# A change to a kernel

A Trainium2 kernel in raw Bass. Each change is traced through the code before it is run; then its result is given, and at the end why.

## The kernel

This version passes the check below. Parts that the changes do not touch are left out, as marked.

~~~python
from contextlib import ExitStack
import concourse.bass as bass
from concourse import mybir
FP32 = mybir.dt.float32
# ... lines 5 to 10 stand in the diff
P = 128
TILES = 8
SLOTS = 5
RING = 3
WIN = 72
SLIM = 40
SLIM_ROUNDS = 19
FAR = 2.0 ** 50
NEG = -1e30
SLOPE = 0.2
EPS = 1e-5
CB = 4
BOOKED = 5
# ... lines 24 to 29 stand in the diff
    GE = P * TILES
    GROUPS = -(-E // GE)
    ROUNDS = (GROUPS - 1) // SLOTS
    LAST = GROUPS - 1
    LAST_E = E - LAST * GE
    LAST_T = next(t for t in range(1, TILES + 1) if LAST_E % t == 0 and LAST_E // t <= P)
    assert LAST == ROUNDS * SLOTS and LAST_T == TILES // 2
    D1 = D + 1
    D2 = D + 2
    CN = CB * P
    CHUNKS = -(-N // CN)
    LAST_N = N - (CHUNKS - 1) * CN
    assert LAST_N <= P and CHUNKS % RING == 1
    FULL = N // P
    NP = CHUNKS * CN
    assert NP >= N + WIN
# ... lines 46 to 49 left out
    assert SLIM_G <= TG <= P and 1 < SLIM_ROUNDS < ROUNDS and EVEN < TG - 1
# ... lines 51 to 57 left out
    LAST_P = (N - FULL * P) // 16 * 16
    assert 0 < LAST_P < N - FULL * P
# ... lines 60 to 62 left out
    MAXW = -(-(N - 1) // SLIM)
    BITS = N.bit_length()
    ctx = ExitStack()
    with ctx:
        def sb(name, shape, dt=FP32):
            return ctx.enter_context(nc.sbuf_tensor(name, shape, dt))
        def sem(name):
            return ctx.enter_context(nc.semaphore(name))
        def sems(name, n):
# ... lines 72 to 77 stand in the diff
        acc = sb("acc", [D1, NP])
        x1 = sb("x1", [P, NP // P, D2])
        src_i = sb("src_i", [P, SLOTS, TILES], INT32)
        src_last = sb("src_last", [P, LAST_T], INT32)
        src_next = sb("src_next", [P, SLOTS, TILES], INT32)
        dst_i = sb("dst_i", [P, SLOTS, TILES], INT32)
        rows = sb("rows", [P, SLOTS, TILES * D2])
        attr = sb("attr", [P, SLOTS, TILES * D])
# ... lines 86 to 93 left out
        drop = sb("drop", [D1, WIN])
        fade = sb("fade", [D1, SLOTS, WIN])
        fade_x = sb("fade_x", [D1, WIN])
        onehot_x = sb("onehot_x", [P, TILES * WIN])
        no_node = sb("no_node", [P, TILES], INT32)
# ... lines 99 to 102 left out
        w0x = sb("w0x", [D1, D1])
# ... lines 104 to 110 left out
        w_prex = sb("w_prex", [D1, D])
# ... lines 112 to 119 left out
        rows_next = hot[:, :, :, :].rearrange("p s i e -> p (s i e)").bitcast(FP32)[:, 0:SLOTS * TILES * D2]\
            .rearrange("p (u e) -> p u e", u=SLOTS)
        rowu = sb("rowu", [P, RING, CB * D])
        colw = sb("colw", [D1, 1, CN])
        colv = sb("colv", [D1, 1, CN])
        rowt = sb("rowt", [P, 1, CB * D])
        den = sb("den", [P, 1, CB])
        rden = sb("rden", [P, 1, CB])
        bst = sb("bst", [P, CB, 6])
        mv = sb("mv", [P, 1, 2 * CB])
        var = sb("var", [P, 2, CB])
# ... lines 131 to 136 stand in the diff
        high = sb("high", [TG, 2])
        steps_i = sb("steps_i", [TG, 2, MAXW], INT32)
        more = sb("more", [TG, 2, MAXW])
        extra = sb("extra", [TG, 2])
        line = sb("line", [1, 2, GROUPS])
        upto = sb("upto", [1, GROUPS])
        run = sb("run", [1, GROUPS])
        win_tab = sb("win_tab", [1, 3, GROUPS + 1], INT32)
        group_no = sb("group_no", [TG, 2], INT32)
        chunk_end = sb("chunk_end", [TG, MCHUNKS], INT32)
# ... lines 147 to 149 left out
        ready = onehot[0:1, :, :].rearrange("p s n -> p (s n)")[:, 0:ROUNDS * MCHUNKS]\
            .rearrange("p (r c) -> p r c", c=MCHUNKS)
        ready_n = sb("ready_n", [1, ROUNDS + 2])
        due_tab = sb("due_tab", [1, ROUNDS + 1], INT32)
# ... lines 154 to 158 left out
        key_i = sb("key_i", [P, NB], INT32)
# ... lines 160 to 167 left out
        src_all = node[:, at_src:at_src16].bitcast(INT32)
# ... lines 169 to 174 left out
        assert AT_SCORE < CHUNKS - 1
        parts = [(0, 1), (1, 2), (2, 4), (4, 6), (6, 8), (8, CHUNKS - 1)]
        s_x = sems("s_x", len(parts) + 1)
        s_w0 = sem("s_w0")
        s_last = sem("s_last")
        s_w = sem("s_w")
        s_dsts = sem("s_dsts")
        s_const = sem("s_const")
# ... lines 183 to 185 left out
        s_line = sem("s_line")
        s_begun = sem("s_begun")
        s_since = sem("s_since")
        s_tab0 = sem("s_tab0")
# ... lines 190 to 193 left out
        a_st = sem("a_st")
# ... lines 195 to 225 left out
        class Edge:
            def __init__(self, n):
                self.src = sems(f"e{n}_src", SLOTS)
                self.dst = sems(f"e{n}_dst", SLOTS)
                self.attr = sems(f"e{n}_attr", SLOTS)
                self.rows = sems(f"e{n}_rows", SLOTS)
                self.free = sem(f"e{n}_free")
# ... lines 233 to 235 left out
        class Top:
            def __init__(self, n):
# ... lines 238 to 244 left out
                self.given = sem(f"{n}_given")
# ... lines 246 to 261 left out
        e0, e1 = Edge(0), Edge(1)
        t0, tx = Top("t0"), Top("tx")
        x0_acc, x1_acc = sem("x0_acc"), sem("x1_acc")
        x0_v, x1_v = sem("x0_v"), sem("x1_v")
        e0_far = sem("e0_far")
        e0_part = sem("e0_part")
# ... lines 268 to 273 stand in the diff
        def p_slope(w, n=TILES):
            return pair[:, 0:n // (TILES // 2), 0:TILES // 2 * w].rearrange("p h (j n) -> p h j n", n=w)
        p_node, p_node2 = bank[6], bank[7]
        p_half, p_half2, p_half3 = (bank[6], bank[7]), (bank[5], bank[2]), (bank[0], bank[1])
        p_line = bank[7][0:1, 0:2 * GROUPS]
        p_begun = bank[7][0:2 * MCHUNKS, 2 * GROUPS:2 * GROUPS + TG]
# ... lines 280 to 285 left out
        def place0(u, it):
            return rows_next[:, u, :] if second(it) else rows[:, u, :]
        def rows0(u, it):
            return place0(u, it).rearrange("p (j d) -> p j d", j=TILES)
        def rows1(u):
            return rows[:, u, 0:TILES * D].rearrange("p (j d) -> p j d", j=TILES)
        def tiles_of(g):
            return LAST_T if g is LAST else TILES
# ... lines 294 to 305 left out
        def first(it):
            return isinstance(it, int) and it == 0
        def second(it):
            return isinstance(it, int) and it == 1
        def x_here(eng, c):
            for i, (a, b) in enumerate(parts):
                if a <= c < b:
                    eng.wait_ge(s_x[i], 16)
            if c == CHUNKS - 1:
                eng.wait_ge(s_x[-1], 16)
        def groups(eng, body, after_round=None, alone=0):
            def one(it, w, then):
                for u in range(SLOTS):
                    body(it * SLOTS + u, it, u, (w,) * (SLOTS - u) + (then,) * (u + 1))
                if after_round:
                    after_round(it)
            for it in range(alone):
                one(it, SLIM, SLIM)
            with eng.Fori(alone, SLIM_ROUNDS - 1) as it:
                one(it, SLIM, SLIM)
            one(SLIM_ROUNDS - 1, SLIM, WIN)
            with eng.Fori(SLIM_ROUNDS, ROUNDS - 1) as it:
                one(it, WIN, WIN)
            one(ROUNDS - 1, WIN, WIN)
            return body(LAST, ROUNDS, 0, (WIN,))
        def named(it, u, ws):
            return f"{u}_{ws[0]}_{isinstance(it, int)}_{it is ROUNDS}_{first(it)}_{second(it)}"
        due_regs = {}
        def due_chunks(eng, k):
            return eng.value_load(due_tab[0:1, bass.ds(k, 1)], min_val=0, max_val=(MCHUNKS + 1) * DUE)
        def due(eng, k, body, packed=None):
            if packed is None:
                packed = due_chunks(eng, k)
            with eng.If((packed & (DUE - 1)) > 0):
                if eng not in due_regs:
                    due_regs[eng] = eng.alloc_register("due"), eng.alloc_register("chunk")
                n_reg, chunk_reg = due_regs[eng]
                eng.reg_alu(n_reg, packed, DUE - 1, ALU.bitwise_and)
                eng.reg_alu(chunk_reg, packed, DUE.bit_length() - 1, ALU.logical_shift_right)
                with eng.Fori(0, eng.snap(n_reg, min_val=0, max_val=MCHUNKS)):
                    body(eng.snap(chunk_reg, min_val=0, max_val=MCHUNKS - 1))
                    eng.reg_add(chunk_reg, chunk_reg, 1)
        def rest(eng, body, last, packed=None):
            due(eng, ROUNDS, body, packed)
            last(MCHUNKS)
        def cols(half):
            return slice(half[0] * P, half[1] * P)
        def nodes(c, blocks):
            return bass.ds(c * MN, blocks * P)
        def every_chunk(*stages):
            for t in range(-max(lead for lead, _ in stages), CHUNKS):
                for lead, body in stages:
# ... lines 358 to 365 stand in the diff
            if u >= BOOKED:
                return 16 * (it + 1)
            return 32 * ROUNDS if it is ROUNDS else 32 * it + 16
        def gathered1(it, u):
            if u >= BOOKED:
                return 16 * TILES * (it + 1)
            if it is ROUNDS:
                return 16 * ((TILES - 1) * (ROUNDS - 1) + TILES + LAST_T)
            return 16 * ((TILES - 1) * it + TILES)
        def fetching(it):
            return it is not ROUNDS and it is not ROUNDS - 1
# ... lines 377 to 380 left out
        class Steps:
            def __init__(self, eng, s, base, most):
                self.eng, self.s, self.base, self.n, self.most = eng, s, base, 0, most
# ... lines 384 to 387 left out
            def wait(self, n=None):
                self.eng.wait_ge(self.s, self.base + (n or self.n))
# ... lines 390 to 396 left out
        def _(sp):
            def indices(to, of, u, landed):
                sp.dma_start(to[:, u, :], of[u * GE:(u + 1) * GE].rearrange("(p j) -> p j", j=TILES)).then_inc(landed, 16)
            indices(src_i, src, 0, e0.src[0])
            sp.dma_start(w0x[0:D, 0:D], w0).then_inc(s_w0, 16)
            sp.dma_start(att[:, 0:1], att_src.rearrange("(d a) -> d a", a=1)).then_inc(s_w0, 16)
            sp.dma_start(att[:, 1:2], att_dst.rearrange("(d a) -> d a", a=1)).then_inc(s_w0, 16)
            for i, (a, b) in enumerate(parts[:-1]):
                if i == 3:
                    for u in range(1, SLOTS):
                        indices(src_i, src, u, e0.src[u])
                sp.dma_start(x1[:, a * CB:b * CB, 0:D], x[a * CN:b * CN, :].rearrange("(b p) d -> p b d", p=P))\
                    .then_inc(s_x[i], 16)
            sp.wait_ge(s_fill, 1)
            sp.dma_start(x1[0:LAST_N, (CHUNKS - 1) * CB, 0:D], x[(CHUNKS - 1) * CN:N, :]).then_inc(s_x[-1], 16)
# ... lines 412 to 420 stand in the diff
            sp.dma_start(w1s[:, :], w1).then_inc(s_w, 16)
            sp.dma_start(w2s[:, :], w2).then_inc(s_w, 16)
            sp.dma_start(b1s[:, :], b1.rearrange("(d a) -> d a", a=1)).then_inc(s_w, 16)
            sp.dma_start(b2s[:, :], b2.rearrange("(d a) -> d a", a=1)).then_inc(s_w, 16)
            sp.dma_start(w0x[D:D1, 0:D], bias0.rearrange("(a d) -> a d", a=1)).then_inc(s_w, 16)
# ... lines 426 to 431 stand in the diff
                    sp.wait_ge(a_row, c + 1)
                    sp.dma_start(table0[bass.ds(c * CN, CN), :].rearrange("(b p) d -> p b d", p=P),
                                 x1[:, bass.ds(c * CB, CB), :]).then_inc(a_st, 16)
                sp.wait_ge(a_row, CHUNKS)
                sp.dma_start(table0[(CHUNKS - 1) * CN:N, :], x1[0:LAST_N, (CHUNKS - 1) * CB, :]).then_inc(a_st, 16)
            def load_edges(e, attrs):
                def body(g, it, u, ws):
                    n, t = (LAST_E, LAST_T) if g is LAST else (GE, TILES)
                    m = n // t
                    sp.wait_ge(e.free, g + 1)
                    if first(it) and not attrs:
                        return
                    if g is LAST:
                        sp.dma_start(dst_i[:, u, :], no_node[:, :]).then_inc(e.pad, 16)
                        sp.wait_ge(e.pad, 16)
                    elif attrs or not second(it):
                        sp.dma_start(src_i[0:m, u, 0:t], src[bass.ds(g * GE, n)].rearrange("(p j) -> p j", j=t))\
                            .then_inc(e.src[u], 16)
                    sp.dma_start(dst_i[0:m, u, 0:t], dst[bass.ds(g * GE, n)].rearrange("(p j) -> p j", j=t))\
                        .then_inc(e.dst[u], 16)
                    if attrs:
                        sp.dma_start(attr[0:m, u, 0:t * D],
# ... lines 454 to 459 stand in the diff
                sp.dma_start(src_i[:, u, 0:TILES - 1], src[bass.ds(g * GE, cut)].rearrange("(p j) -> p j", j=TILES - 1))\
                    .then_inc(e1.src[u], 16)
                sp.dma_start(dst_i[:, u, 0:TILES - 1], dst[bass.ds(g * GE, cut)].rearrange("(p j) -> p j", j=TILES - 1))\
                    .then_inc(e1.dst[u], 16)
                sp.dma_start(dst_i[:, u, TILES - 1:TILES], dst[bass.ds(g * GE + cut, P)].rearrange("(p j) -> p j", j=1))\
                    .then_inc(e1.dst[u], 16)
                sp.dma_start(attr[:, u, 0:(TILES - 1) * D],
                             edge_attr[bass.ds(g * GE, cut), :].rearrange("(p j) d -> p (j d)", j=TILES - 1))\
                    .then_inc(e1.attr[u], 16)
                sp.dma_start(attr[:, u, (TILES - 1) * D:TILES * D], edge_attr[bass.ds(g * GE + cut, P), :])\
                    .then_inc(e1.attr[u], 16)
            def load_booked_src(it):
                sp.wait_ge(g_src16, it + 1)
                for k in range(BOOKED):
                    at = ((it + (it is not ROUNDS - 1)) * SLOTS + k) * GE + P * (TILES - 1)
                    sp.dma_start(src_all[:, k * P:(k + 1) * P],
                                 src[bass.ds(at, P)].rearrange("(p e) -> p e", p=1).broadcast_to([P, P]))\
# ... lines 477 to 480 left out
            def store_end(dram, stored):
                for a, b in ((0, LAST_P), (LAST_P, N - FULL * P)):
                    sp.dma_start(dram[FULL * P + a:FULL * P + b, :], by_block(rowt[:, 0, :])[a:b, REST_B - 1, :])\
                        .then_inc(stored, 16)
            def load_table(c):
# ... lines 486 to 490 left out
                if full < b:
                    sp.dma_start(h32[0:N - FULL * P, FULL, :], table1[FULL * P:N, :]).then_inc(landed, 16)
            plain = load_edges(e1, True)
            def load1(g, it, u, ws):
                if booked(it, u):
                    load_booked(g, u)
                else:
                    plain(g, it, u, ws)
                if u == 0 and it is not ROUNDS and not first(it):
                    load_booked_src(it)
                if first(it) and u == SLOTS - 2:
# ... lines 502 to 504 left out
                    store_end(table1, m_st)
                    load_booked_src(it)
                if first(it) and u == SLOTS - 1:
                    sp.wait_ge(h_zero, 1)
                    sp.wait_ge(m_st, STORED)
# ... lines 510 to 516 stand in the diff
            store_half(out, f_st)
            sp.wait_ge(f_o, MCHUNKS + 2)
            store_end(out, f_st)
        @block.gpsimd
        def _(pool):
            pool.memset(ident[:, :], 0.0).then_inc(s_const, 1)
            pool.wait_ge(s_const, 1)
            pool.affine_select(out=ident[:, :], in_=ident[:, :], compare_op=ALU.not_equal, fill=1.0,
                               base=0, pattern=[[-1, P]], channel_multiplier=1).then_inc(s_const, 1)
            pool.iota(group_no[:, :], pattern=[[SLIM_G, 2]], base=1, channel_multiplier=1)
            pool.iota(chunk_end[:, :], pattern=[[MN, MCHUNKS]], base=MN, channel_multiplier=0)
            pool.iota(steps_i[:, 0, :], pattern=[[SLIM, MAXW]], base=SLIM, channel_multiplier=0)
            pool.iota(steps_i[:, 1, :], pattern=[[WIN, MAXW]], base=WIN, channel_multiplier=0).then_inc(s_const, 1)
            pool.iota(key_i[:, :], pattern=[[P, NB]], base=0, channel_multiplier=1)
            pool.iota(iota[:, 0:CN], pattern=[[1, CN]], base=0, channel_multiplier=0).then_inc(s_const, 1)
            pool.wait_ge(s_const, 4)
# ... lines 533 to 539 stand in the diff
                                                    bass.IndirectOffsetOnAxis(ap=src_last[:, j:j + 1], axis=0))\
                                .then_inc(e.rows[u], 16)
                        return
                    pool.wait_ge(e.src[u], 16 * (it + 1))
                    pool.sem_inc(g_go, 1)
                    if e is e0 and first(it):
                        for j in range(TILES):
                            pool.indirect_dma_start(rows0(u, it)[:, j, 0:D], None, x,
                                                    bass.IndirectOffsetOnAxis(ap=src_i[:, u, j:j + 1], axis=0))\
                                .then_inc(e.rows[u], 16)
                        if u == SLOTS - 1:
                            pool.wait_ge(a_st, 16 * CHUNKS)
                            pool.wait_ge(a_peak, CHUNKS + RING)
# ... lines 553 to 564 stand in the diff
                return body
            groups(pool, gather(e0, table0, D2), alone=2)
            pool.wait_ge(m_st, STORED)
            groups(pool, gather(e1, table1, D), alone=1)
        @block.scalar
        def _(act):
            for k, n in ((0, TG), (1, TG - 1)):
                for a, b in ((0, EVEN), (EVEN, n)):
                    act.dma_start(dsts[a:b, k, :],
                                  dst[(k * SLIM_G + a) * GE:(k * SLIM_G + b) * GE].rearrange("(p e) -> p e", e=GE))\
                        .then_inc(s_dsts, 16)
            tail = E - LAST * GE
            rep = 64
            assert (GE - tail) % rep == 0 and tail >= rep
            act.dma_start(dsts[TG - 1:TG, 1, 0:tail], dst[LAST * GE:E].rearrange("(p e) -> p e", p=1))\
                .then_inc(s_dsts, 16)
            act.dma_start(dsts[TG - 1:TG, 1, tail:GE].rearrange("p (a b) -> p a b", b=rep),
                          dst[E - rep:E].rearrange("(p a b) -> p a b", p=1, a=1)
                          .broadcast_to([1, (GE - tail) // rep, rep])).then_inc(s_dsts, 16)
            a, b = parts[-1]
            act.dma_start(x1[:, a * CB:b * CB, 0:D], x[a * CN:b * CN, :].rearrange("(b p) d -> p b d", p=P))\
                .then_inc(s_x[len(parts) - 1], 16)
            act.wait_ge(s_const, 4)
            for c in range(1, CHUNKS):
                last = act.activation(iota[:, columns(c)], iota[:, 0:CN], ACT.Copy, bias=float(c * CN))
            last.then_inc(s_const, 1)
            def turned(c, u, r):
                act.wait_ge(a_t, c + 1)
                act.activation(acc[0:D, columns(c)], bank[6][0:D, :], ACT.Copy).then_inc(a_tc, 1)
            def columns0(c, u, r):
                act.wait_ge(a_col, c + 1)
                act.activation(adst[:, columns(c)], bank[u][:, :], ACT.Copy)
# ... lines 597 to 608 stand in the diff
                    last = act.activation(wide(onehot[:, u, :], w)[:, j, :], iota[:, bass.ds(lo, w)], ACT.Square,
                                          scale=FAR, bias=far_dst[:, u, j:j + 1])
                last.then_inc(t0.away, 1)
            def given(g, it, u, w):
                lo = act.snap(act_lo[u], min_val=0, max_val=N - 1)
                act.wait_ge(t0.shift, g + 1)
                act.activation(p_dst[:, 0:w], adst[:, bass.ds(lo, w)], ACT.Copy)
# ... lines 616 to 623 stand in the diff
                    away(g + 1, it + (u + 1) // SLOTS, (u + 1) % SLOTS, ws[1])
                act.wait_ge(t0.shift, g + 2)
                act.activation(p_slope(w, tiles_of(g)), by_half(score[:, :], w, tiles_of(g)), ACT.Copy, scale=SLOPE).then_inc(t0.slope, 1)
                act.wait_ge(t0.newp, g + 1)
                act.activation(p_newp[:, 0:w], newp[:, 0:w], ACT.Copy).then_inc(t0.newpb, 1)
                if g is not LAST:
                    if u < SLOTS - 1:
                        given(g + 1, it, u + 1, ws[1])
                    else:
                        given(g + 1, it + 1, 0, ws[1])
                act.wait_ge(t0.score, g + 1)
                act.activation(fade[:, u, 0:w], drop[:, 0:w], ACT.Exp)
                act.activation(onehot[:, u, 0:tiles_of(g) * w], score[:, 0:tiles_of(g) * w], ACT.Exp).then_inc(t0.w, 1)
                further = act.value_load(win_tab[0:1, 1, bass.ds(g, 1)], min_val=0, max_val=MAXW)
                with act.If(further > 0):
                    before = act.value_load(win_tab[0:1, 2, bass.ds(g, 1)], min_val=0, max_val=GROUPS * MAXW)
                    with act.Fori(0, further) as k:
# ... lines 641 to 646 stand in the diff
            act.wait_ge(s_tab, 2)
            def table_for(f, k):
                act.activation(unused[:, k:k + 1], zeros[0:1, 0:1], f)
            def middle(c, blocks=MB):
                table_for(ACT.Tanh, 0)
                act.wait_ge(m_rden, c + 1)
                for b in range(blocks):
                    last = act.activation(rowu[:, 0, b * D:(b + 1) * D], p_node[:, b * D1:b * D1 + D], ACT.Tanh,
                                          scale=rden[:, 0, b:b + 1])
# ... lines 656 to 660 left out
                act.activation(x1[:, bass.ds(c * MB, blocks), 0:D], by_block(xs[:, 0, :])[:, 0:blocks, :], ACT.Copy)
                act.wait_ge(m_x1t, c + 1)
                act.activation(colw[0:D, 0, 0:blocks * P], p_node2[0:D, 0:blocks * P], ACT.Copy).then_inc(m_colw, 1)
                act.wait_ge(m_colw, c + 1)
                act.activation(acc[0:D, nodes(c, blocks)], colw[0:D, 0, 0:blocks * P], ACT.Copy).then_inc(m_acc, 1)
# ... lines 666 to 677 left out
            def middle_last(c):
                table_for(ACT.Tanh, 0)
                for k, (a, b) in enumerate(HALVES):
                    act.wait_ge(m_rden, c + 1 + k)
                    for i in range(a, b):
                        last = act.activation(rowu[:, 0, i * D:(i + 1) * D],
                                              p_half[k][:, (i - a) * D1:(i - a) * D1 + D], ACT.Tanh,
                                              scale=rden[:, 0, i:i + 1])
# ... lines 686 to 689 left out
                for k, (a, b) in enumerate(HALVES):
                    act.wait_ge(m_x1t, c + 1 + k)
                    act.activation(colw[0:D, 0, cols((a, b))], p_half[k][0:D, 0:HALF * P], ACT.Copy).then_inc(m_colw, 1)
                table_for(ACT.Gelu, 2)
                for k, (a, b) in enumerate(HALVES):
# ... lines 695 to 701 left out
                act.activation(acc[0:D, nodes(c, REST_B)], colw[0:D, 0, 0:REST_B * P], ACT.Copy).then_inc(m_acc, 1)
                act.activation(x1[:, bass.ds(c * MB, REST_B), 0:D], by_block(xs[:, 0, :]), ACT.Copy)
            act.sem_inc(t0.w, 1)
            act.sem_inc(m_st, 16)
            act.sem_inc(f_st, 16)
            act.sem_inc(t0.shift, 1)
            away(0, 0, 0, SLIM)
            act.wait_ge(a_peak, CHUNKS + RING)
            given(0, 0, 0, SLIM)
# ... lines 711 to 714 left out
            groups(act, weights, middle_due, alone=2)
# ... lines 716 to 730 left out
            def final_last(c):
                table_for(ACT.Gelu, 2)
                for k, (a, b) in enumerate(HALVES):
# ... lines 734 to 736 left out
                for k, (a, b) in enumerate(HALVES):
# ... lines 738 to 746 left out
            def feed(g, it, u):
                act.wait_ge(e1_msg, g + 1)
                act.wait_ge(e1.dst[u], loaded1(it, u))
                act.activation(p_dst1, dst_i[:, u, :], ACT.Copy)
                act.wait_ge(e1.attr[u], loaded1(it, u))
                act.activation(p_attr, attr[:, u, :], ACT.Copy).then_inc(e1_fed, 1)
            def shorten_src(it):
                act.wait_ge(g_src, 16 * BOOKED * (it + 1))
                if not first(it):
                    act.wait_ge(g_hot, it * ERA)
                act.activation(src16[:, :, 0:ROW3], src_all.rearrange("p (r e) -> p r e", r=3), ACT.Copy)\
                    .then_inc(g_src16, 1)
            def ahead(g, it, u, ws):
                if first(it):
                    if u == 0:
                        shorten_src(it)
                    for c in MARKED[u]:
                        act.wait_ge(h_in[min(c, ERA - 2)], 16 if c < ERA - 2 else 48)
                        act.activation(tab[:, piece(c), 0, :], h32[:, piece(c), :], ACT.Copy).then_inc(h_hi, 1)
                        act.wait_ge(h_rest, c + 1)
                        act.activation(tab[:, piece(c), 1, :], h32[:, piece(c), :], ACT.Copy).then_inc(h_mid, 1)
                if g is not LAST:
# ... lines 769 to 773 left out
            act.sem_inc(e1_msg, 1)
            act.sem_inc(g_src16, 1)
            act.wait_ge(h_zero, 1)
            feed(0, 0, 0)
            groups(act, ahead, final_due, alone=1)
# ... lines 779 to 781 left out
        def _(pe):
            pe.wait_ge(s_w0, 16 * 3)
            pe.wait_ge(s_const, 2)
# ... lines 785 to 803 left out
            def lines(c, u, r):
                if c == AT_LINES:
                    pe.wait_ge(s_tab0, 1)
                    for k, n in enumerate(TAB_G):
# ... lines 808 to 811 left out
                    pe.transpose(p_begun, begun[:, :, :].rearrange("p c k -> p (c k)"), ident[0:TG, 0:TG])\
                        .then_inc(s_line, 1)
                if c == AT_WINDOWS + 1:
                    pe.wait_ge(s_begun, 1)
# ... lines 816 to 818 left out
            pe.wait_ge(a_peak, CHUNKS + RING)
            pe.matmul(p_acc0, zeros[:, 0:D1], zeros[:, 0:WIN], start=True, stop=True).then_inc(e0.acc, 1)
# ... lines 821 to 826 left out
            def window_sum(total, weights, it, u, tiles, w, most=TILES):
                for j in tiles:
                    last = pe.matmul(total[:, 0:w], rows0(u, it)[:, j, 0:D1], wide(weights, w)[:, j, :],
                                     start=j == 0, stop=j == most - 1)
                return last
            def attend(g, it, u, ws):
                w = ws[0]
                further = pe.value_load(win_tab[0:1, 1, bass.ds(g, 1)], min_val=0, max_val=MAXW)
                with pe.If(further > 0):
                    before = pe.value_load(win_tab[0:1, 2, bass.ds(g, 1)], min_val=0, max_val=GROUPS * MAXW)
# ... lines 837 to 841 left out
                pe.wait_ge(t0.w, g + 2)
                pe.wait_ge(e0.free, g + SLOTS)
                if g is LAST:
                    window_sum(p_acc0, onehot[:, u, :], it, u, range(LAST_T), w, LAST_T).then_inc(e0.acc, 1)
# ... lines 846 to 849 left out
                spread_top(t0, g + 2, ws[1])
                window_sum(p_acc0, onehot[:, u, :], it, u, range(TILES // 2, TILES), w).then_inc(e0.acc, 1)
            def middle(c, blocks=MB):
                pe.wait_ge(m_col, c + 1)
                for b in range(blocks):
                    last = pe.matmul(p_node[:, b * D1:(b + 1) * D1], colv[:, 0, b * P:(b + 1) * P], w0x[:, :],
# ... lines 856 to 867 left out
            spread_top(t0, 1, SLIM)
# ... lines 869 to 894 left out
            pe.matmul(p_acc1, zeros[:, 0:D], zeros[:, 0:WIN], start=True, stop=True).then_inc(e1.acc, 1)
# ... lines 896 to 923 left out
            def gather_sum(g, it, u, ws):
# ... lines 925 to 927 left out
                elif it is ROUNDS - 1 and u == SLOTS - 1:
                    pe.wait_ge(g_out, (ROUNDS - 1) * 2 + 1)
# ... lines 930 to 932 left out
                pe.wait_ge(e1.free, g + SLOTS)
# ... lines 934 to 947 left out
            pe.wait_ge(e1.free, GROUPS + SLOTS)
            def final_last(c):
                for k, half in enumerate(HALVES):
                    if k == 0:
                        pe.wait_ge(f_var, c + 1)
                    pe.matmul(p_half[k][0:D, 0:HALF * P], w1s[:, :],
                              acc[0:D, c * MN + half[0] * P:c * MN + half[1] * P], start=True, stop=True).then_inc(f_y1, 1)
# ... lines 955 to 966 left out
        def _(v):
            v.sem_inc(e0.free, SLOTS - 1)
            v.sem_inc(e1.free, SLOTS - 1)
            v.sem_inc(a_peak, RING)
            v.memset(x1[:, N // P:NP // P, 0:D], 0.0).then_inc(s_fill, 1)
# ... lines 972 to 981 left out
            v.memset(w0x[0:D, D:D1], 0.0).then_inc(s_fill, 1)
            v.memset(rows[:, :, :].rearrange("p s (j d) -> p (s j) d", d=D2)[:, :, D:D1], 1.0)
            v.wait_ge(s_fill, 2)
            v.wait_ge(s_w0, 16 * 3)
# ... lines 986 to 996 left out
            def rows_made(c, u, r):
# ... lines 998 to 1002 left out
                v.tensor_reduce(chunk[:, :, D1], by_block(rowu[:, u, :]), AX.X, ALU.add).then_inc(a_row, 1)
            spare = attr[:, 3, :].rearrange("p (j d) -> p j d", j=TILES)
            def score_column(u):
                v.wait_ge(e0.rows[u], 16 * TILES)
# ... lines 1007 to 1009 left out
                v.tensor_reduce(rows0(u, 0)[:, :, D1], spare, AX.X, ALU.add).then_inc(e0_score, 1)
            def spans():
                v.wait_ge(s_dsts, 16 * 6)
                v.wait_ge(s_const, 3)
# ... lines 1014 to 1025 left out
                v.tensor_reduce(extra[:, :], more[:, :, :], AX.X, ALU.add).then_inc(s_tab0, 1)
# ... lines 1027 to 1032 left out
            def windows_made():
                v.wait_ge(s_line, 1)
                v.tensor_reduce(begun_col[:, :], p_begun, AX.X, ALU.max)
                v.tensor_copy(line[:, :, :].rearrange("p a g -> p (a g)"), p_line).then_inc(s_begun, 1)
                v.wait_ge(s_begun, 1)
# ... lines 1038 to 1042 left out
            def due_made():
                v.wait_ge(s_since, 1)
                v.wait_ge(s_const, 5)
# ... lines 1046 to 1053 left out
                v.tensor_reduce(ready_n[:, 1:ROUNDS + 1], ready[:, :, :], AX.X, ALU.add).then_inc(s_v, 1)
# ... lines 1055 to 1066 left out
            v.wait_ge(a_peak, CHUNKS + RING)
# ... lines 1068 to 1111 left out
            def attend(g, it, u, ws):
# ... lines 1113 to 1115 left out
                v.wait_ge(t0.away, g + 1)
                v.wait_ge(t0.given, g + 1)
# ... lines 1118 to 1123 left out
                v.wait_ge(t0.w, g + 1)
                v.tensor_tensor(wide(score, w, n), wide(other, w, n), over_tiles(p_dst[:, 0:w], w, n), ALU.add)\
                    .then_inc(t0.shift, 1)
# ... lines 1127 to 1129 left out
                v.wait_ge(t0.slope, g + 1)
                st.step(v.tensor_tensor(by_half(score, w, n), by_half(score, w, n), p_slope(w, n), ALU.max))
                candidate(st, t0, g + 1, here, w)
                v.tensor_tensor(newp[:, 0:w], cand[:, 0:w], peak[:, here], ALU.max).then_inc(t0.newp, 1)
                v.wait_ge(t0.newp, g + 1)
# ... lines 1135 to 1137 left out
                v.wait_ge(e0.acc, g + 1)
                v.tensor_tensor(acc[:, before_here], acc[:, before_here], p_acc0[:, 0:w], ALU.add).then_inc(e0.free, 1)
                v.wait_ge(t0.newpb, g + 1)
                v.tensor_tensor(wide(score, w, n), wide(score, w, n), over_tiles(p_newp[:, 0:w], w, n), ALU.subtract)\
                    .then_inc(t0.score, 1)
                st.step(v.tensor_tensor(peak[:, here], cand[:, 0:w], peak[:, here], ALU.max))
                st.done()
                with v.If(further > 0):
                    before = v.value_load(win_tab[0:1, 2, bass.ds(g, 1)], min_val=0, max_val=GROUPS * MAXW)
                    v.reg_mov(at_reg, lo)
                    with v.Fori(0, further) as k:
                        v.wait_ge(t0.w, g + 2)
                        v.wait_ge(e0.free, g + SLOTS)
                        v.reg_add(at_reg, at_reg, w)
                        at = v.snap(at_reg, min_val=0, max_val=N - 1)
# ... lines 1153 to 1174 left out
            def normed(st, y, blocks, made, rooted, n, to, given):
# ... lines 1176 to 1178 left out
                v.sem_inc(s_mark, 1)
# ... lines 1180 to 1195 left out
                last.then_inc(given, 1)
# ... lines 1197 to 1212 left out
            def normed_last(st, y, made, rooted, n, to, given):
# ... lines 1214 to 1223 left out
                for half in HALVES:
# ... lines 1225 to 1227 left out
                    last.then_inc(given, 1)
# ... lines 1229 to 1245 left out
            def middle_due(it):
                v.wait_ge(e0.free, it * SLOTS + 2 * SLOTS - 1)
# ... lines 1248 to 1252 left out
            v.wait_ge(e0.acc, GROUPS + 1)
            v.tensor_tensor(acc[:, bass.ds(prev, WIN)], acc[:, bass.ds(prev, WIN)], fade[:, 0, :], ALU.mult).then_inc(s_v, 1)
            v.wait_ge(s_v, 9)
            v.tensor_tensor(acc[:, bass.ds(prev, WIN)], acc[:, bass.ds(prev, WIN)], p_acc0, ALU.add).then_inc(e0.free, 1)
            v.wait_ge(e0.free, GROUPS + SLOTS)
# ... lines 1258 to 1261 left out
            v.sem_inc(g_done, 1)
            v.sem_inc(g_out, 1)
            v.sem_inc(f_var, 1)
# ... lines 1265 to 1289 left out
            def multiplied(it, u, tiles):
                v.wait_ge(e1.rows[u], gathered1(it, u))
                return v.tensor_tensor(rows[:, u, 0:tiles * D], rows[:, u, 0:tiles * D], p_attr[:, 0:tiles * D], ALU.mult)
            def multiplied_fetched(it, u):
                v.wait_ge(g_out, it * 2 + (u > 0))
                at = slice((TILES - 1) * D, TILES * D)
                return v.tensor_tensor(rows[:, u, at], got[:, u, :], p_attr[:, at], ALU.mult)
            def added(g, prev, w):
                v.wait_ge(e1.acc, g + 1)
                here = bass.ds(prev, w)
                v.tensor_tensor(acc[0:D, here], acc[0:D, here], p_acc1[:, 0:w], ALU.add).then_inc(e1.free, 1)
            def message(g, it, u, ws):
# ... lines 1302 to 1310 left out
                else:
# ... lines 1312 to 1314 left out
                    multiplied(it, u, tiles_of(g) - booked(it, u)).then_inc(e1_msg, 1)
                    added(g, prev, w)
                after = None if g is LAST else load_window(g + 1)
                with v.If(further > 0):
                    before = v.value_load(win_tab[0:1, 2, bass.ds(g, 1)], min_val=0, max_val=GROUPS * MAXW)
                    v.reg_mov(at_reg, lo)
                    with v.Fori(0, further) as k:
                        v.reg_add(at_reg, at_reg, w)
                        at = v.snap(at_reg, min_val=0, max_val=N - 1)
                        v.tensor_tensor(wide(onehot_x, w), over_window(dst_i[:, u, :], w),
                                        over_tiles(iota[:, bass.ds(at, w)], w), ALU.is_equal).then_inc(x1_hot, 1)
                        v.wait_ge(x1_acc, before + k + 1)
                        v.wait_ge(e1.free, g + SLOTS)
# ... lines 1328 to 1356 left out
            def final_due(it):
                v.wait_ge(e1.free, it * SLOTS + 2 * SLOTS - 1)
# ... lines 1359 to 1362 left out
            v.wait_ge(e1.acc, GROUPS + 1)
            v.wait_ge(e1.free, GROUPS + SLOTS - 1)
            v.tensor_tensor(acc[0:D, bass.ds(prev, WIN)], acc[0:D, bass.ds(prev, WIN)], p_acc1, ALU.add)\
                .then_inc(e1.free, 1)
            v.wait_ge(e1.free, GROUPS + SLOTS)
            def final_last(c):
                st = Steps(v, f_v, c * 7, 9)
                for k, half in enumerate(HALVES):
                    v.wait_ge(f_g2, c + 1 + k)
                    v.tensor_tensor(colv[0:D, 0, cols(half)], colv[0:D, 0, cols(half)],
                                    acc[0:D, c * MN + half[0] * P:c * MN + half[1] * P], ALU.add).then_inc(f_s, 1)
# ... lines 1374 to 1401 left out
~~~

## The check

Each version is built for the chip and then run in the instruction-level simulator with its race detector on. The run must end, and the outputs must be finite and agree with the reference within bounds. A version can fail by a data race, a semaphore race, a deadlock, NaN or inf, wrong values, a read of memory that it has not written, or a refusal by the build. The simulator fills memory that was never written with NaN and refuses most reads of bytes that still belong to an earlier tile. The race detector takes semaphore waits and drains, with what follows from them, as order. Queue order serves between TensorE's matmuls and transposes, except in the row-tile case below; on another engine it does not order a compute instruction's write after an earlier compute instruction's read, whatever the distance. It also counts as data races, when nothing orders them, two engines on one PSUM bank and 32-partition quadrant, reads included; two matmuls from different row tiles of one tiling mode into one bank and quadrant; and two Pool instructions in which different Q7 cores both read or both write the same 16 partitions, the cores being counted from each operand's start partition. A wait on an engine's compute instruction covers its earlier compute instructions. Most reads of SBUF or PSUM bytes last written under another tensor's name are refused, padding included.

## Change 1, to the kernel above

~~~diff
--- before.py
+++ after.py
@@ -5,6 +5,7 @@
 INT32 = mybir.dt.int32
 INT16 = mybir.dt.int16
 BF16 = mybir.dt.bfloat16
+BYTE = mybir.dt.uint8
 ALU = mybir.AluOpType
 ACT = mybir.ActivationFunctionType
 AX = mybir.AxisListType
@@ -24,6 +25,7 @@
 PART = 7
 ROW3, ROW3_PITCH = 214, 216
 HOTS = 2
+BY_SYNC = 112
 def gnn(nc, x, src, dst, edge_attr, w0, att_src, att_dst, bias0, w_pre, b_pre, w1, b1, w2, b2, out):
     N, D = x.shape
     E = src.shape[0]
@@ -72,6 +74,7 @@
             return [sem(f"{name}{i}") for i in range(n)]
         table0 = nc.dram_tensor("table0", (N, D2), FP32, kind="Internal").ap()
         table1 = nc.dram_tensor("table1", (N, D), FP32, kind="Internal").ap()
+        row_at = nc.dram_tensor("row_at", (ROUNDS, P), INT32, kind="Internal").ap()
         iota = sb("iota", [P, NP], mybir.dt.int16)
         node = sb("node", [P, 2 * NP])
         adst, peak = node[:, 0:NP], node[:, NP:2 * NP]
@@ -131,6 +134,10 @@
         rstd = sb("rstd", [P, 1, CB])
         newton = sb("newton", [P, CB])
         unused = sb("unused", [1, 4])
+        single = sb("single", [P, D2])
+        sync_at = sb("sync_at", [1, BY_SYNC], INT32)
+        act_at = sb("act_at", [1, P - BY_SYNC], INT32)
+        made_at = attr[0:ROUNDS, SLOTS - 1, 0:P].bitcast(INT32)
         dsts = attr[0:TG, :, :].rearrange("p s n -> p (s n)")[:, 0:2 * GE].bitcast(INT32)\
             .rearrange("p (k e) -> p k e", k=2)
         low = sb("low", [TG, 2])
@@ -268,6 +275,12 @@
         e0_score = sem("e0_score")
         e1_hot, e1_msg, x1_hot = sem("e1_hot"), sem("e1_msg"), sem("x1_hot")
         e1_fed = sem("e1_fed")
+        e0_sync_row, SYNC_ROW = s_w0, 16 * 3
+        e0_sync_at, SYNC_AT = s_x[0], 16
+        e0_act_row, ACT_ROW = s_dsts, 16 * 6
+        e0_act_at, ACT_AT = s_x[len(parts) - 1], 16
+        e0_single, SINGLE = s_tab0, 1
+        e0_sync_go, e0_act_go = s_line, s_begun
         p_top, p_topb, p_newp = bank[0][0:WIN, 0:P], bank[1][:, 0:WIN], bank[1][:, P:P + WIN]
         p_acc0, px_acc0 = bank[2][0:D1, 0:WIN], bank[2][0:D1, P:P + WIN]
         p_src, p_dst = bank[5][:, 0:TILES], bank[5][:, P:P + WIN]
@@ -358,8 +371,21 @@
                     c = t + lead
                     if 0 <= c < CHUNKS:
                         body(c, c % RING, c // RING)
-        def gathered(g, it):
+        def rowed(it, u):
+            return u == SLOTS - 1 and not first(it) and it is not ROUNDS - 1 and it is not ROUNDS
+        def gathered(g, it, u):
+            if u == SLOTS - 1:
+                return 16 * (TILES + (TILES - 1) * it + (it is ROUNDS - 1))
             return 16 * (TILES * it + (LAST_T if g is LAST else TILES))
+        def placed(it, u):
+            if u == SLOTS - 1:
+                return 16 * (2 * it + (it is not ROUNDS - 1))
+            return 16 * (it + 1)
+        def row_bytes(eng, reg):
+            at = eng.snap(reg, True, min_val=0, max_val=(N - 1) * D2 * 4)
+            return table0.rearrange("n d -> (n d)").bitcast(BYTE)[bass.ds(at, D2 * 4)].rearrange("(a b) -> a b", a=1)
+        def row_place(p):
+            return single[p:p + 1, :].bitcast(BYTE)
         def booked(it, u):
             return u < BOOKED and it is not ROUNDS and not first(it)
         def loaded1(it, u):
@@ -412,9 +438,10 @@
             for u in range(SLOTS):
                 indices(dst_i, dst, u, e0.dst[u])
             for u in range(SLOTS):
+                t = TILES - rowed(1, u)
                 sp.wait_ge(e0.src[u], 16)
-                sp.dma_start(src_next[:, u, :],
-                             src[(SLOTS + u) * GE:(SLOTS + u + 1) * GE].rearrange("(p j) -> p j", j=TILES))\
+                sp.dma_start(src_next[:, u, 0:t],
+                             src[(SLOTS + u) * GE:(SLOTS + u) * GE + t * P].rearrange("(p j) -> p j", j=t))\
                     .then_inc(e0.src[u], 16)
             sp.dma_start(w_prex[0:D, :], w_pre).then_inc(s_w, 16)
             sp.dma_start(w_prex[D:D1, :], b_pre.rearrange("(a d) -> a d", a=1)).then_inc(s_w, 16)
@@ -426,6 +453,8 @@
             sp.wait_ge(s_fill, 2)
             sp.dma_start(acc[D:D1, :].rearrange("o (a b) -> o a b", b=P), ones[0:NP // P, :]).then_inc(s_w, 16)
             sp.dma_start(src_last[0:LAST_E // LAST_T, :], src[LAST * GE:E].rearrange("(p j) -> p j", j=LAST_T))\
+                .then_inc(s_last, 16)
+            sp.dma_start(made_at, src[0:ROUNDS * SLOTS * GE].rearrange("(r e) -> r e", r=ROUNDS)[:, SLOTS * GE - P:SLOTS * GE])\
                 .then_inc(s_last, 16)
             def store_table():
                 with sp.Fori(0, CHUNKS - 1) as c:
@@ -454,6 +483,45 @@
                                      edge_attr[bass.ds(g * GE, n), :].rearrange("(p j) d -> p (j d)", j=t))\
                             .then_inc(e.attr[u], 16)
                 return body
+            SHARE = -(-BY_SYNC // SLOTS)
+            PORTION = [(k * SHARE, min((k + 1) * SHARE, BY_SYNC)) for k in range(SLOTS)]
+            def fetch_rows(it, portion):
+                a, b = PORTION[portion]
+                if portion == 0:
+                    sp.wait_ge(e0_sync_at, SYNC_AT + 16 * it)
+                    sp.wait_ge(e0_single, SINGLE + it - 1)
+                    sp.sem_inc(e0_sync_go, 1)
+                regs = [sp.alloc_register(f"row{k}_{it}") for k in range(a, b)]
+                sp.load(regs, sync_at[0:1, a:b])
+                for k, reg in enumerate(regs, a):
+                    sp.dma_start(row_place(k), row_bytes(sp, reg)).then_inc(e0_sync_row, 16)
+            whole = load_edges(e0, False)
+            def load0(g, it, u, ws):
+                if rowed(it, u):
+                    cut = P * (TILES - 1)
+                    sp.wait_ge(e0.free, g + 1)
+                    if not second(it):
+                        sp.dma_start(src_i[:, u, 0:TILES - 1],
+                                     src[bass.ds(g * GE, cut)].rearrange("(p j) -> p j", j=TILES - 1)).then_inc(e0.src[u], 16)
+                    sp.dma_start(dst_i[:, u, 0:TILES - 1],
+                                 dst[bass.ds(g * GE, cut)].rearrange("(p j) -> p j", j=TILES - 1)).then_inc(e0.dst[u], 16)
+                    sp.dma_start(dst_i[:, u, TILES - 1:TILES],
+                                 dst[bass.ds(g * GE + cut, P)].rearrange("(p j) -> p j", j=1)).then_inc(e0.dst[u], 16)
+                else:
+                    whole(g, it, u, ws)
+                if first(it) or it is ROUNDS:
+                    return
+                if u < 2 and not second(it):
+                    fetch_rows(it - 1, SLOTS - 2 + u)
+                if it is ROUNDS - 1:
+                    return
+                if u == 1:
+                    if second(it):
+                        sp.wait_ge(a_st, 16 * CHUNKS)
+                        sp.wait_ge(e0_act_at, ACT_AT + 16)
+                    sp.dma_start(sync_at[:, :], row_at[bass.ds(it, 1), 0:BY_SYNC]).then_inc(e0_sync_at, 16)
+                if u >= 2:
+                    fetch_rows(it, u - 2)
             def load_booked(g, u):
                 cut = P * (TILES - 1)
                 sp.wait_ge(e1.free, g + 1)
@@ -510,7 +578,7 @@
                     for c in range(ERA):
                         load_table(c)
             store_table()
-            groups(sp, load_edges(e0, False), alone=2)
+            groups(sp, load0, alone=2)
             sp.wait_ge(e0.free, GROUPS + SLOTS)
             groups(sp, load1, alone=1)
             sp.wait_ge(f_o, MCHUNKS + 1)
@@ -533,7 +601,7 @@
             def gather(e, table, width):
                 def body(g, it, u, ws):
                     if g is LAST:
-                        pool.wait_ge(s_last, 16)
+                        pool.wait_ge(s_last, 16 * 2)
                         pool.wait_ge(e.free, LAST + 1)
                         for j in range(LAST_T):
                             pool.indirect_dma_start(rows[:, u, j * width:(j + 1) * width], None, table,
@@ -553,12 +621,12 @@
                         return
                     if e is e0 and second(it):
                         pool.wait_ge(e.rows[u], 16 * TILES)
-                        for j in range(TILES):
+                        for j in range(TILES - rowed(it, u)):
                             pool.indirect_dma_start(rows_next[:, u, j * width:(j + 1) * width], None, table,
                                                     bass.IndirectOffsetOnAxis(ap=src_next[:, u, j:j + 1], axis=0))\
                                 .then_inc(e.rows[u], 16)
                         return
-                    for j in range(TILES - (e is e1 and booked(it, u))):
+                    for j in range(TILES - (booked(it, u) if e is e1 else rowed(it, u))):
                         pool.indirect_dma_start(rows[:, u, j * width:(j + 1) * width], None, table,
                                                 bass.IndirectOffsetOnAxis(ap=src_i[:, u, j:j + 1], axis=0))\
                             .then_inc(e.rows[u], 16)
@@ -597,12 +665,16 @@
                 act.activation(zcol[:, u, :], bank[3 + u][:, :], ACT.Copy, scale=SLOPE).then_inc(a_colc, 1)
             act.sem_inc(a_tc, 1)
             every_chunk((1, turned), (0, columns0))
+            act.wait_ge(s_last, 16 * 2)
+            act.activation(made_at, made_at, ACT.Copy, scale=float(D2 * 4)).then_inc(s_const, 1)
+            act.wait_ge(s_const, 6)
+            act.dma_start(row_at, made_at).then_inc(e0_act_at, 16)
             act_lo = [act.alloc_register(f"window{u}") for u in range(SLOTS)]
             def away(g, it, u, w):
                 first = act.value_load(win_tab[0:1, 0, bass.ds(g, 1)], min_val=0, max_val=(MAXW + 1) << BITS)
                 act.reg_alu(act_lo[u], first, (1 << BITS) - 1, ALU.bitwise_and)
                 lo = act.snap(act_lo[u], min_val=0, max_val=N - 1)
-                act.wait_ge(e0.dst[u], 16 * (it + 1))
+                act.wait_ge(e0.dst[u], placed(it, u))
                 act.activation(far_dst[:, u, :], dst_i[:, u, :], ACT.Copy, scale=-FAR).then_inc(e0_far, 1)
                 act.wait_ge(e0_far, g + 1)
                 for j in range(tiles_of(g)):
@@ -616,8 +688,28 @@
                 if first(it):
                     act.wait_ge(e0_score, g + 1)
                 else:
-                    act.wait_ge(e0.rows[u], gathered(g, it))
-                act.activation(p_src, rows0(u, it)[:, :, D1], ACT.Copy).then_inc(t0.given, 1)
+                    act.wait_ge(e0.rows[u], gathered(g, it, u))
+                t = TILES - rowed(it, u)
+                if rowed(it, u):
+                    act.wait_ge(e0_sync_row, SYNC_ROW + 16 * BY_SYNC * it)
+                    act.wait_ge(e0_act_row, ACT_ROW + 16 * (P - BY_SYNC) * it)
+                    act.activation(rows0(u, it)[:, t, :], single[:, :], ACT.Copy)
+                    act.activation(p_src[:, t:TILES], single[:, D1:D2], ACT.Copy).then_inc(e0_single, 1)
+                act.activation(p_src[:, 0:t], rows0(u, it)[:, 0:t, D1], ACT.Copy).then_inc(t0.given, 1)
+            def load_row_numbers(it):
+                if second(it):
+                    act.wait_ge(e0_act_at, ACT_AT + 16)
+                act.dma_start(act_at[:, :], row_at[bass.ds(it, 1), BY_SYNC:P]).then_inc(e0_act_at, 16)
+            def fetch_rows(it, part):
+                half = (P - BY_SYNC) // 2
+                if part == 0:
+                    act.wait_ge(e0_act_at, ACT_AT + 16 * (1 + it))
+                    act.wait_ge(e0_single, SINGLE + it - 1)
+                    act.sem_inc(e0_act_go, 1)
+                regs = [act.alloc_register(f"row{part}_{k}_{it}") for k in range(half)]
+                act.load(regs, act_at[0:1, part * half:(part + 1) * half])
+                for k, reg in enumerate(regs, part * half):
+                    act.dma_start(row_place(BY_SYNC + k), row_bytes(act, reg)).then_inc(e0_act_row, 16)
             def weights(g, it, u, ws):
                 w = ws[0]
                 if g is not LAST and u > 0:
@@ -641,6 +733,11 @@
                         act.wait_ge(tx.score, before + k + 1)
                         act.activation(fade_x[:, 0:w], drop[:, 0:w], ACT.Exp)
                         act.activation(onehot_x[:, 0:TILES * w], score[:, 0:TILES * w], ACT.Exp).then_inc(tx.w, 1)
+                if rowed(it, SLOTS - 1):
+                    if u == 0:
+                        load_row_numbers(it)
+                    if u in (1, 2):
+                        fetch_rows(it, u - 1)
                 if u == SLOTS - 1 and it is not ROUNDS - 1:
                     away(g + 2, it + 1, 1, ws[2])
             act.wait_ge(s_const, 5)
~~~

### Trace

1. The hunks in order.
- Constants: BYTE and BY_SYNC=112.
- DRAM: `row_at` (ROUNDS, P).
- SBUF: `single`, `sync_at`, `act_at`, and the view `made_at` over attr slot 4.
- Semaphores: `s_w0`, `s_x[0]`, `s_dsts`, `s_x[5]`, `s_tab0`, `s_line`, `s_begun` get second uses.
- Helpers: `rowed`, `gathered`, `placed`, `row_bytes`, `row_place`.
- SP: `src_next` of slot 4 shortened to 7 tiles, `made_at` loaded (s_last), `fetch_rows` and `load0` added.
- Pool: s_last wait raised to 32, one gather fewer for slot 4.
- ACT: scales `made_at`, stores `row_at`, copies the eighth tile from `single`, loads its 16 row numbers and fetches those rows.

2. Edge layout. In a rowed group the first 896 edges are `(p j)` with j=7, and the last 128 are one per partition. `dst_i` is split that way, and `src_next` at u=4 takes 9*GE to 9*GE+896. Row r of `made_at` is `[SLOTS*GE - P:SLOTS*GE]` of round r, the last 128 edges of its slot 4. Source and destination agree.

3. Are the offsets exact? ACT computes in fp32: node number times D2*4. `iota` is int16 over NP columns, so N is below 32768. With D2=66 the product is below 8.7 million, under 2^24. The byte view then takes D2*4 bytes at that offset, at most (N-1)*D2*4, in bounds. Both sides of each row DMA are [1, D2*4] bytes.

4. Who writes `made_at`, and does it hit `dsts`? `dsts` takes the first 2*GE=2048 words; with D=64, slot 4 starts at 4*512=2048. Disjoint. SP loads it, ACT waits `s_last` 32 (both DMAs complete), scales in place, waits `s_const` 6 and stores. The counts are 4 from Pool, 5 from the ACT iota copies, 6 here; v's wait for 5 is met by ACT's earlier instruction. Layer 2 overwrites attr slot 4 only after SP has waited `e0_act_at` 32, so the store's read is over.

5. e0.rows[4]. Round 0 gives 8 gathers. Round 1: 15, and the formula is 8+7. Middle round 10: 8+70=78, and 8+7*10 matches. Round R-1: 8+7(R-2)+8=7R+2, and 8+7(R-1)+1=7R+2. LAST uses slot 0 and the old formula.

6. e0.dst[4]. Round 0: 16. Round 1: 16+32=48, formula 16*(2+1). Round R-1: 16+32(R-2)+16=32(R-1), formula 16*2*(R-1). e0.src[4] still gains 16 a round: 16, 32 through `src_next`, 48, and so on, as Pool waits.

7. Identity tests such as `it is not ROUNDS - 1` in `placed`, called from `away(g + 1, it + (u + 1) // SLOTS, ...)`. For u=3 an int gets +0. `p_line` and `p_begun` fit a bank only if 2*GROUPS+TG is at most 512, so ROUNDS is small and the ints are the same object. A loop value stays a non-int. This holds.

8. The row semaphores. Portions are 23, 23, 23, 23 and 20, sum 112. Round 1 brings s_w0 to 48+1792, which is ACT's wait; round 2 to 48+3584. ACT's share is two parts of 8, 96+256*it. Early waits on s_w0 (48) and s_dsts (96) precede layer-1 attention through `a_peak`. The final s_w0 value is 48+1792*(R-2), which may pass 65,535 for R near 39; how large a semaphore may be is not settled here.

9. Can `single` be overwritten early? Both fetchers wait `e0_single` at 1+it-1 before part 0. For it=2 that is 2, set by ACT's p_src copy from `single` in round 1, an instruction after the copy into rows, so it covers both reads. All 128 partitions are written before ACT reads: the two full-count waits.

10. Is ACT's write of tile 7 in rows free? ACT first waits e0.rows[4], which follows Pool's gather, e0.src, and SP's `e0.free, g + 1`. PE's old matmul reads are therefore over. PE reads the new tile after t0.w, a later ACT instruction. In round 1 the destination is `rows_next`, under the name of `hot`; all 66 columns are written. The p_src writes [7:8] and [0:7] are both ACT's and disjoint.

11. Does table0 exist before row fetches? SP waits a_st 16*CHUNKS at it=1, u=1. ACT's first fetch is in weights(6), after given(5) waited for round-1 gathers that Pool issued after its own a_st wait. Closed.

12. Deadlock? SP finishes portions 3 and 4 of round it-1 at groups 5it and 5it+1, needing e0.free 5it+2, which attend(5it-3) gives. The rows are needed by given(5it-1), inside weights(5it-2), later. At group 5it+2 SP waits for `e0_single` it: all rows are already issued, so ACT gets there. Round R-1 runs portions 3 and 4 for R-2, then stops. No cycle.

13. `e0_act_at`: 16, row_at 32, then 32+16*it; the fetch wait is 16+16*(1+it), equal. ACT waits 32 before its first load, so SP's wait for 32 cannot be met by a mix. `e0_sync_at`: 16+16*it, equal.

14. Are the number buffers reread safely? `act_at`: `act.load` for a round feeds DMAs whose completion ACT waits for in given, before the next load. `sync_at`: at u=1 SP loads portion 4 of it-1 into registers, issues those DMAs, then overwrites `sync_at`. Only SP's program order lies between the read and the write. The read is a register load whose values the next DMAs need for their addresses before the overwrite is issued, so in the machine it is over. Whether the detector counts that is not printed; this remains the riskiest access.

15. Build. `alloc_register` runs 23 at a time with distinct names; simultaneous life is one portion. SP and ACT issue plain, non-casting DMAs. SBUF growth is 264+448+64 bytes. Allocator lines are not printed.

16. Forecast: counts, layout and reuse all close. The doubts are the `sync_at` overwrite, held by the register load finishing before the DMAs that use it, along with register pressure and the large semaphore value. A pass is the likelier result.

Verdict before the run: it passes the check (chance of passing: 66 in 100).

### Result

The version passed the check. It also gave the right result on a Trainium2 chip.

## Why change 1 passed

A near version failed with a data race:

~~~text
RaceCondition: Single-core race (core 0)
READ(row_at) without proper synchronization with prior op WRITE(row_at) that updates s_x5 to 48, but this READ only waited on s_x5 >= 32. Both are SDMA packets (numbered per (queue, engine) ring, over the whole run, in the order their producers registered them): prior is packets on HWDGE queue of Activation (qActDynamicHW) engines 0,1,2,3,4,5,6,7,8,9,10,11,12 (#8 on engine 0); current is packets on HWDGE queue of Activation (qActDynamicHW) engines 0 (#9 on engine 0): same ring (engine 0), but no packet from #8 up to (not including) #9 carries DMB, and a bit on the later packet itself orders no [cut]
[cut]
~~~

From that version to this one (the hunks that bear on the fault; 2 others are left out):

~~~diff
--- before.py
+++ after.py
@@ -517,5 +519,5 @@
                     if second(it):
                         sp.wait_ge(a_st, 16 * CHUNKS)
-                        sp.wait_ge(e0_act_at, ACT_AT + 16 * 2)
+                        sp.wait_ge(e0_act_at, ACT_AT + 16)
                     sp.dma_start(sync_at[:, :], row_at[bass.ds(it, 1), 0:BY_SYNC]).then_inc(e0_sync_at, 16)
                 if u >= 2:
@@ -648,6 +650,4 @@
                           dst[E - rep:E].rearrange("(p a b) -> p a b", p=1, a=1)
                           .broadcast_to([1, (GE - tail) // rep, rep])).then_inc(s_dsts, 16)
-            act.dma_start(made_at, src[0:ROUNDS * SLOTS * GE].rearrange("(r e) -> r e", r=ROUNDS)[:, SLOTS * GE - P:SLOTS * GE])\
-                .then_inc(e0_act_at, 16)
             a, b = parts[-1]
             act.dma_start(x1[:, a * CB:b * CB, 0:D], x[a * CN:b * CN, :].rearrange("(b p) d -> p b d", p=P))\
@@ -657,8 +657,4 @@
                 last = act.activation(iota[:, columns(c)], iota[:, 0:CN], ACT.Copy, bias=float(c * CN))
             last.then_inc(s_const, 1)
-            act.wait_ge(e0_act_at, ACT_AT + 16)
-            act.activation(made_at, made_at, ACT.Copy, scale=float(D2 * 4)).then_inc(s_const, 1)
-            act.wait_ge(s_const, 6)
-            act.dma_start(row_at, made_at).then_inc(e0_act_at, 16)
             def turned(c, u, r):
                 act.wait_ge(a_t, c + 1)
@@ -670,4 +666,8 @@
             act.sem_inc(a_tc, 1)
             every_chunk((1, turned), (0, columns0))
+            act.wait_ge(s_last, 16 * 2)
+            act.activation(made_at, made_at, ACT.Copy, scale=float(D2 * 4)).then_inc(s_const, 1)
+            act.wait_ge(s_const, 6)
+            act.dma_start(row_at, made_at).then_inc(e0_act_at, 16)
             act_lo = [act.alloc_register(f"window{u}") for u in range(SLOTS)]
             def away(g, it, u, w):
@@ -698,9 +698,11 @@
                 act.activation(p_src[:, 0:t], rows0(u, it)[:, 0:t, D1], ACT.Copy).then_inc(t0.given, 1)
             def load_row_numbers(it):
+                if second(it):
+                    act.wait_ge(e0_act_at, ACT_AT + 16)
                 act.dma_start(act_at[:, :], row_at[bass.ds(it, 1), BY_SYNC:P]).then_inc(e0_act_at, 16)
             def fetch_rows(it, part):
                 half = (P - BY_SYNC) // 2
                 if part == 0:
-                    act.wait_ge(e0_act_at, ACT_AT + 16 * (2 + it))
+                    act.wait_ge(e0_act_at, ACT_AT + 16 * (1 + it))
                     act.wait_ge(e0_single, SINGLE + it - 1)
                     act.sem_inc(e0_act_go, 1)
~~~

The easiest break is DRAM `row_at`. ACT stores it with `act.dma_start(row_at, made_at)` and later reads one row back into `act_at` on the same queue. The skill page on DMA says that two DMAs through one engine are not ordered and that only the full completion count is. The near version had three increments of `s_x[5]` up to and including that store, 16 each: `made_at` and the x part (32 together) and `row_at` (48). ACT waited for 32 before scaling, and `load_row_numbers` had no wait. The message names exactly this: the write brings `s_x5` to 48, the read waited only for 32, and sharing the ring of engine 0 orders nothing. SP did wait for 48.

Here `made_at` is counted on `s_last`, so the store brings `s_x[5]` to 32. `if second(it): act.wait_ge(e0_act_at, ACT_AT + 16)` holds the first read until then, and later rounds follow on the same engine. SP waits for the same 32. That wait is clean because ACT's own load, which adds the next 16, is issued only after 32 is reached. The fetch wait, `ACT_AT + 16 * (1 + it)`, equals 32+16*it, the count after that round's load.

The trace in hindsight. The forecast was right. Step 13 decided it: "ACT waits 32 before its first load" is the line that the near version lacked. The step used it only to clear SP's wait of a mix and never named ACT's own read of `row_at`. The recounts agree: 7R+2 gathers, 32(R-1) for dst, 48+1792*it and 96+256*it for the rows, portions of 23 and 20. The result settles for this build and these shapes the `sync_at` overwrite, the register pressure and the semaphore total. Steps 3, 4, 10 and 15 took D=64 or D2=66, and the value of D is not printed; step 15's one portion of live registers was a guess, and step 8's size of ROUNDS stayed open.

To carry over. When a DRAM scratch is written by one DMA and read by a later DMA of the same engine, add up the semaphore to the write's full count and find a wait for that count before the first read. Queue order does not replace it.
